# A change to a kernel

A Trainium2 kernel in raw Bass. Each change is traced through the code before it is run; then its result is given, and at the end why.

## The inputs

The reference program's inputs, by name, type and shape:

~~~text
x: float32 [64, 64, 256]
cond_512: float32 [64, 128]
itok_BxS_0_999: int32 [64, 64]
itok_BxS_0_4: int32 [64, 64]
cond_64: float32 [64, 64]
fside_Bx32_0: float32 [64, 32]
mask_BxS_ik0: int32 [64, 64]
L0_cond_down_project: float32 [256, 64]
L0_cond_down_gamma: float32 [128, 64]
L0_cond_down_beta: float32 [128, 64]
L0_cond_up_project: float32 [64, 256]
L0_cond_up_gamma: float32 [128, 256]
L0_cond_up_beta: float32 [128, 256]
L1_cond_W_dec: float32 [128, 7710]
L1_cond_b_dec: float32 [7710]
L1_cond_V: float32 [30, 256]
L2_cond_k_aff_w: float32 [256, 128]
L2_cond_k_aff_b: float32 [256]
L2_cond_k_w: float32 [256, 256]
L2_cond_k_b: float32 [256]
L2_cond_o_aff_w: float32 [256, 128]
L2_cond_o_aff_b: float32 [256]
L2_cond_o_w: float32 [256, 256]
L2_cond_o_b: float32 [256]
L3_cond_pw_g: float32 [250, 256]
L3_cond_pw_b: float32 [250, 256]
L3_cond_cp_g: float32 [5, 256]
L3_cond_cp_b: float32 [5, 256]
L3_cond_tm_g: float32 [5, 256]
L3_cond_tm_b: float32 [5, 256]
L3_cond_ms_g: float32 [3, 256]
L3_cond_ms_b: float32 [3, 256]
L3_cond_mem_W1: float32 [128, 256]
L3_cond_mem_b1: float32 [256]
L3_cond_mem_W2: float32 [256, 256]
L3_cond_mem_b2: float32 [256]
L3_cond_mem_g: float32 [256]
L3_cond_mem_be: float32 [256]
L3_cond_noi_W1: float32 [64, 256]
L3_cond_noi_b1: float32 [256]
L3_cond_noi_W2: float32 [256, 256]
L3_cond_noi_b2: float32 [256]
L3_cond_noi_g: float32 [256]
L3_cond_noi_be: float32 [256]
L3_cond_res_W1: float32 [32, 256]
L3_cond_res_b1: float32 [256]
L3_cond_res_W2: float32 [256, 256]
L3_cond_res_b2: float32 [256]
L3_cond_res_g: float32 [256]
L3_cond_res_be: float32 [256]
L3_cond_int_W1: float32 [1536, 256]
L3_cond_int_b1: float32 [256]
L3_cond_int_W2: float32 [256, 256]
L3_cond_int_b2: float32 [256]
L3_cond_int_g: float32 [256]
L3_cond_int_be: float32 [256]
L3_cond_aw: float32 [6]
~~~

## The kernel

This version passes the check below. Parts that the changes do not touch are left out, as marked.

~~~python
from contextlib import ExitStack
import concourse.bass as bass
from concourse import mybir
F32 = mybir.dt.float32
BF16 = mybir.dt.bfloat16
I32 = mybir.dt.int32
ALU = mybir.AluOpType
ACT = mybir.ActivationFunctionType
AX = mybir.AxisListType
B, S, D = 64, 64, 256
CB = 8
N = CB * S
NC = B // CB
NT = N // 128
NH, HD = 16, 16
H0 = 64
K1 = 30
NP = 3
TERMS = ((0, 0), (0, 1), (1, 0), (1, 1), (0, 2), (2, 0))
LN_EPS = 1e-5
DEMOD_EPS = 1e-8
SCALE = HD ** -0.5
QG = 16
MLPS = ("mem", "noi", "res")
def build(nc, t, out):
    ctx = ExitStack()
    with ctx:
        def sb(name, shape, dt=F32):
            return ctx.enter_context(nc.sbuf_tensor(name, shape, dt))
        def sem(name):
            return ctx.enter_context(nc.semaphore(name))
# ... lines 32 to 100 left out
        def flat(ap):
            return ap.rearrange("p a b -> p (a b)")
# ... lines 103 to 106 left out
        fsT = xnT[0:32, 0, 128:128 + B]
        dgam = xnT[:, 0, 192:256]
        dbet = xnT[:, 0, 256:320]
        bdec = xnT[:, 1, 0:60].rearrange("p (a k) -> p a k", a=2)
        bdec_last = xnT[0:K1, 1, 64:65]
        aw = xnT[:, 1, 72:78]
        awx = xnT[:, 1, 80:96]
        tabT = xnT[:, 1, 96:122].rearrange("p (a r) -> p a r", a=2)
        style2 = xnT[:, 1, 128:384].rearrange("p (l a b) -> p l a b", l=2, a=2)
        ugam = hnT[:, 0, 0:D]
        ubet = hnT[:, 0, D:2 * D]
        affT = hnT[:, 1, :].rearrange("p (l i) -> p l i", l=2)
        mw1 = {"mem": hid[:, 0, 0:D], "noi": hid[0:64, 0, D:2 * D], "res": hid[0:32, 1, 0:D]}
        ep_f32 = ep[:, :, :, :].rearrange("p a b c -> p (a b c)").bitcast(F32)
        mw2 = {"mem": tmp_o[:, 0, :].rearrange("p (k j) -> p k j", k=2),
               "noi": tmp_o[:, 1, :].rearrange("p (k j) -> p k j", k=2),
               "res": ep_f32[:, 0:2 * D].rearrange("p (k j) -> p k j", k=2)}
        sq = x1r[:, :, :].rearrange("p l (k o) -> p l k o", k=2)
        rows = flat(pwgb[0:B, :, :])[:, 0:6 * D].rearrange("p (r j) -> p r j", r=6)
        rows2 = h1[0:B, :, :]
        mx = ep_f32[:, 512:896].rearrange("p (m a b) -> p m a b", m=3, a=2)
        mth = ep_f32[:, 896:1280].rearrange("p (m a b) -> p m a b", m=3, a=2)
        mvec = xn[0:B, 0:3, :]
        mvT = flat(x1r[:, :, :])[:, 0:384].rearrange("p (m a b) -> p m a b", m=3, a=2)
        src5 = flat(x2T[0:5, :, :])
        src3 = flat(x2k[0:3, :, :])
        parts5 = flat(hid[0:5, :, :]).bitcast(BF16).rearrange("p (s c) -> p s c", s=2)
        parts5l = tT[0:5, 0, :].bitcast(BF16)
        parts3 = flat(hnT[0:3, :, :]).bitcast(BF16).rearrange("p (s c) -> p s c", s=2)
        parts3l = ind[0:3, :].bitcast(BF16)
        b2src = x2k[32:33, 0, :]
        b2p = flat(x2k[32:33, :, :])[:, D:D + 3 * D // 2].bitcast(BF16).rearrange("p (s c) -> p s c", s=3)
        pp = ctx.enter_context(nc.psum_tensor("pp", [128, 4 * 512], F32))
        ph = ctx.enter_context(nc.psum_tensor("ph", [128, 1024], F32))
        pk = ctx.enter_context(nc.psum_tensor("pk", [128, 1024], F32))
        P01, P23 = pp[:, 0:1024], pp[:, 1024:2048]
        P0, P1, P2 = pp[:, 0:512], pp[:, 512:1024], pp[:, 1024:1536]
        kx_dram = nc.dram_tensor("kx_dram", [CB, HD, NH, NP * S], BF16, kind="Internal").ap()
        av_dram = nc.dram_tensor("av_dram", [CB, NH, HD, S], F32, kind="Internal").ap()
        ex_dram = nc.dram_tensor("ex_dram", [CB, NH, NH, NP * S], BF16, kind="Internal").ap()
        u_dram = nc.dram_tensor("u_dram", [128, 2, B * 32], F32, kind="Internal").ap()
        x1_dram = nc.dram_tensor("x1_dram", [128, NC, 2 * N], F32, kind="Internal").ap()
        s_cond = sem("conditioning_loaded"); s_load = sem("layers_loaded"); s_late = sem("late_loads"); s_wdec = [sem("w_dec_half0"), sem("w_dec_half1")]
        s_const = sem("constants_set"); s_tab = sem("tables_moved"); s_zero = sem("bd_zeroed")
        s_settled = sem("settled")
        ps_par = sem("ps_params"); ps_u = sem("ps_u_parts"); ps_mh = sem("ps_mlp_hidden")
        ps_ss = sem("ps_demod_sums"); ps_h2 = sem("ps_mlp_out"); ps_vT = sem("ps_mlp_out_T"); ps_vec = sem("ps_vec")
        ps_tb = sem("ps_table_shifts")
        vs_par = sem("vs_params"); vs_sq = sem("vs_squares"); vs_ss = sem("vs_demod_sums"); vs_aw = sem("vs_aw")
        vs_w1 = sem("vs_w1_scaled"); vs_mlp = sem("vs_mlp_hidden"); vs_u = sem("vs_u"); d_usave = sem("u_saved")
        d_u = sem("u_chunk_loaded"); vs_mv = sem("vs_mlp_variance")
        vs_vec = sem("vs_mlp_out"); vs_vT = sem("vs_mlp_out_T"); vs_row = sem("vs_vec_rows")
        vs_parts = sem("vs_parts"); vs_seq = sem("vs_seq"); vs_last = sem("vs_setup_done")
        vs_last_u = sem("vs_u_last")
        as_aw = sem("as_aw_exp"); as_mx = sem("as_mlp_pre"); as_mth = sem("as_mlp_tanh")
        gs_dem = sem("gs_demod"); gs_rs = sem("gs_mlp_rstd"); g_pw = sem("g_pw_now")
        d_x = sem("x_loaded"); d_x1w = sem("x1_stored"); d_x1r = sem("x1_back"); d_kxw = sem("kx_stored")
        d_td = sem("keys_loaded"); d_bdk = sem("key_blocks_loaded"); d_v = sem("values_loaded")
        d_exw = sem("exp_stored"); d_bde = sem("exp_blocks_loaded"); d_ow = sem("av_stored"); d_or = sem("attnT_loaded")
        d_idx = sem("indices_loaded"); d_pw = [sem(f"pw_gathered{i}") for i in range(NT)]; d_out = sem("out_stored")
        p_xT = sem("p_xT"); p_down = sem("p_down"); p_db = sem("p_db"); p_up = sem("p_up"); p_ub = sem("p_ub")
        p_u = sem("p_u"); p_v1 = sem("p_v1"); p_kx = sem("p_kx"); p_g = sem("p_scores");
        p_av = sem("p_av"); p_o = sem("p_o"); p_x2k = sem("p_x2k"); p_xnT = sem("p_xnT"); p_tg = sem("p_tm_gain")
        p_sg = sem("p_ms_gain"); p_cg = sem("p_cp_gain"); p_hnT = sem("p_hnT"); p_hx = sem("p_hid_x")
        p_ht = sem("p_hid_t"); p_hs = sem("p_hid_s"); p_hid = sem("p_hid"); p_y = sem("p_y")
        a_xT = sem("a_xT"); a_act0 = sem("a_act0"); a_ex = sem("a_ex"); a_kp0 = sem("a_kp0");
        a_kp1 = sem("a_kp1"); a_ep0 = sem("a_ep0"); a_ep1 = sem("a_ep1")
        v_er = sem("v_ex_rest"); v_ep = sem("v_ex_parts"); v_kr = sem("v_kx_rest"); v_kp = sem("v_kx_parts")
        a_x2k = sem("a_x2k")
        a_xnT = sem("a_xnT"); a_hnT = sem("a_hnT"); a_th = sem("a_th")
        v_t1 = sem("v_t1"); v_row_in = sem("v_row_in"); v_t2 = sem("v_t2"); v_max = sem("v_max")
        v_dif = sem("v_dif"); v_row_mid = sem("v_row_mid"); v_up = sem("v_up"); v_x0a = sem("v_x0a")
        v_x0 = sem("v_x0"); v_u1 = sem("v_u1"); v_x1 = sem("v_x1"); v_ys = sem("v_ys"); v_kx = sem("v_kx")
        v_o = sem("v_o"); v_x2 = sem("v_x2"); v_bn = [sem(f"v_bn{i}") for i in range(3)]
        v_mv = [sem(f"v_mv{i}") for i in range(3)]; v_xn = sem("v_xn"); v_h1a = sem("v_h1a"); v_h1 = sem("v_h1")
        v_hn = sem("v_hn"); v_tT = sem("v_tT"); v_sT = sem("v_sT"); v_hT = sem("v_hT"); v_hid = sem("v_hid")
        v_rz = sem("v_rz"); v_av = sem("v_av"); v_yn = sem("v_yn"); v_yg = sem("v_yg")
        g_oh = sem("g_onehot"); g_ind = sem("g_ind"); g_ao = sem("g_ao")
        g_ve = [sem(f"g_ve{i}") for i in range(3)]; g_rs = [sem(f"g_rstd{i}") for i in range(3)]
        g_x2b = sem("g_x2b"); g_y = sem("g_y")
        def after(eng, s, c, n=1):
            if isinstance(c, int) and c < 0:
                return
            eng.wait_ge(s, (c + 1) * n)
        def settled(eng):
            eng.sem_inc(s_settled, 1)
        def per_batch(ap, rows_, c):
            return ap[:, bass.ds(c * CB, CB)].unsqueeze(2).to_broadcast([rows_, CB, S])
        def per_batch2(ap, c):
            return ap[:, :, bass.ds(c * CB, CB)].unsqueeze(3).to_broadcast([128, 2, CB, S])
        def by_batch(ap):
            return ap.rearrange("p (b s) -> p b s", s=S)
        def by_batch2(ap):
            return ap.rearrange("p a (b s) -> p a b s", s=S)
        def halves(ap):
            return ap.rearrange("p (a n) -> p a n", a=2)
        def first(c):
            return isinstance(c, int) and c == 0
        def stages(step, eng, networks=None, small_tables=None):
            step(0, None, None, None)
            if networks:
                networks()
            step(1, 0, None, None)
            if small_tables:
                small_tables()
            step(2, 1, 0, None)
            with eng.Fori(3, NC - 1) as i:
                step(i, i - 1, i - 2, i - 3)
            step(NC - 1, NC - 2, NC - 3, NC - 4)
            step(None, NC - 1, NC - 2, NC - 3)
            step(None, None, NC - 1, NC - 2)
            step(None, None, None, NC - 1)
        block = ctx.enter_context(nc.Block())
        cond_loads = (
            (condT, t["condT"]), (dgam, t["dgam"]), (dbet, t["dbet"]), (ugam, t["ugam"]), (ubet, t["ubet"]),
            (affT[:, 0, :], t["kaffT"]), (affT[:, 1, :], t["oaffT"]), (cols[:, :], t["cols"]),
            (bdec_last, t["bdec_last"]), (ident[:, :], t["ident"]))
        layer_loads = (
            (batch_eye[:, :], t["batch_eye"]), (w_down[:, :, 0:H0], t["down"]), (bdec, t["bdec"]),
            (w_up[:, 0:D], t["up"]), (kwT[:, :, :], t["kwT"]), (owT[:, :, :], t["owT"]), (v1[:, :], t["V"]))
        late_loads = (
            (c64T, t["c64T"]), (fsT, t["fsT"]), (aw, t["aw"].broadcast_to([128, 6])),
            (mw1["mem"], t["mem_W1"]), (mw1["noi"], t["noi_W1"]), (mw1["res"], t["res_W1"]),
            (mw2["mem"], t["mem_W2"]), (mw2["noi"], t["noi_W2"]), (mw2["res"], t["res_W2"]),
            (rows, t["rows"][0:1, 0:6, :].broadcast_to([B, 6, D])),
            (rows2, t["rows"][0:1, 6:10, :].broadcast_to([B, 4, D])),
            (w1[:, :, :], t["w1"]), (w2[:, :, :], t["w2"]), (tabT, t["tabT"]),
            (src5[:, 0:D], t["cp_g"]), (src5[:, D:2 * D], t["tm_g"]), (src3[:, 2 * D:3 * D], t["ms_g"]),
            (b2src, t["b2"]), (pw_idx[:, :], t["pw_idx"]), (rowclass[:, :], t["rowclass"]),
            (last_gb[:, :, :], t["last_gb"].broadcast_to([128, 2, D])))
        COND, LAYERS, LATE = 16 * len(cond_loads), 16 * len(layer_loads), 16 * len(late_loads)
        @block.sync
        def _(sp):
            for dst, src in cond_loads:
                sp.dma_start(dst, src).then_inc(s_cond, 16)
            sp.dma_start(xin[:, :, :], t["x"][:, 0:NT, :]).then_inc(d_x, 16)
            for f in range(2):
                sp.dma_start(w_dec[:, :, 128 * f:128 + f * (D - 127)],
                             t["w_dec"][:, :, 128 * f:128 + f * (D - 127)]).then_inc(s_wdec[f], 16)
            for dst, src in layer_loads:
                sp.dma_start(dst, src).then_inc(s_load, 16)
            for dst, src in late_loads:
                sp.dma_start(dst, src).then_inc(s_late, 16)
            sp.wait_ge(s_const, 12)
            for i in range(4):
                sp.wait_ge(vs_u, 4 * (i // 2) + 4)
                sp.dma_start(u_dram[:, i // 2, 1024 * (i % 2):1024 * (i % 2) + 1024], u_pieces[i]
                             ).then_inc(d_usave, 16)
            sp.wait_ge(d_usave, 64)
            def small_tables():
                sp.wait_ge(vs_parts, 1)
                for s in range(3):
                    sp.dma_start(tables[5 * s:5 * s + 5, :], parts5[:, s, :] if s < 2 else parts5l
                                 ).then_inc(s_tab, 16)
                    sp.dma_start(tables[15 + 3 * s:18 + 3 * s, :], parts3[:, s, :] if s < 2 else parts3l
                                 ).then_inc(s_tab, 16)
                    sp.dma_start(b2_parts[s:s + 1, :], b2p[:, s, :]).then_inc(s_tab, 16)
            def step(a, b, d, e):
                if a is not None:
                    after(sp, p_u, a - 1)
                    sp.dma_start(u_chunk[:, :, :, :].rearrange("p i b k -> p i (b k)"),
                                 u_dram[:, :, bass.ds(a * CB * 32, CB * 32)]).then_inc(d_u, 16)
                if d is not None:
                    after(sp, d_x1w, d, 16)
                    after(sp, v_x2, d - 1, 2)
                    sp.dma_start(x1r[:, :, :].rearrange("p a n -> p (a n)"),
                                 x1_dram[:, bass.ds(d, 1), :].rearrange("p c n -> p (c n)")).then_inc(d_x1r, 16)
                if a is not None and not (isinstance(a, int) and a == NC - 1):
                    after(sp, p_xT, a)
                    sp.dma_start(xin[:, :, :], t["x"][:, bass.ds((a + 1) * NT, NT), :]).then_inc(d_x, 16)
                if b is not None:
                    after(sp, v_ep, b, 2)
                    settled(sp)
                    after(sp, d_bde, b - 1, 128)
                    sp.dma_start(ex_dram.rearrange("b h j s -> (b h) j s"), ep[:, :, :, :].rearrange("p j c s -> p j (c s)")
                                 ).then_inc(d_exw, 16)
                    after(sp, d_exw, b, 16)
                    for q in range(CB):
                        r = slice(16 * q, 16 * q + 16)
                        sp.dma_start(bd[r, r, :, :].rearrange("j h c s -> j h (c s)"),
                                     ex_dram[q].rearrange("h j s -> j h s")).then_inc(d_bde, 16)
                    after(sp, g_oh, b - 1)
                    sp.dma_start(idx_rows[0:15, :], t["c_idx"][0:1, bass.ds(b * N, N)].broadcast_to([15, N])
                                 ).then_inc(d_idx, 16)
                    sp.dma_start(idx_rows[15:24, :], t["m_idx"][0:1, bass.ds(b * N, N)].broadcast_to([9, N])
                                 ).then_inc(d_idx, 16)
                if a is not None:
                    after(sp, v_x1, a)
                    sp.dma_start(x1_dram[:, bass.ds(a, 1), :].rearrange("p c n -> p (c n)"),
                                 x1[:, :, :].rearrange("p a n -> p (a n)")).then_inc(d_x1w, 16)
                    after(sp, v_kp, a)
                    settled(sp)
                    after(sp, d_v, a - 1, 128)
                    for f in range(2):
                        sp.dma_start(kx_dram[:, 8 * f:8 * f + 8, :, :].rearrange("b d h s -> (d h) b s"),
                                     kp[:, f, :, :, :].rearrange("p b c s -> p b (c s)")).then_inc(d_kxw, 16)
                    after(sp, d_kxw, a, 32)
                    after(sp, p_g, a - 1)
                    after(sp, d_bdk, a - 1, 128)
                    sp.dma_start(td[:, :, :, :].rearrange("p h c s -> p h (c s)"), kx_dram.rearrange("b d h s -> (b d) h s")).then_inc(d_td, 16)
                    after(sp, p_av, a - 1, 4)
                    if first(a):
                        sp.wait_ge(s_zero, 1)
                    for q in range(CB):
                        r = slice(16 * q, 16 * q + 16)
                        sp.dma_start(bd[r, r, :, :].rearrange("p h c s -> p h (c s)"),
                                     kx_dram[q].rearrange("d h s -> d h s")).then_inc(d_bdk, 16)
                if b is not None:
                    after(sp, v_av, b, 4)
                    settled(sp)
                    after(sp, d_or, b - 1, 32)
                    sp.dma_start(av_dram.rearrange("b h d s -> (b h) d s"), av[:, :, :]).then_inc(d_ow, 16)
                if b is not None:
                    after(sp, d_ow, b, 16)
                    after(sp, p_o, b - 1)
                    for f in range(2):
                        sp.dma_start(attnT[:, f, :].rearrange("p (b s) -> p b s", s=S),
                                     av_dram[:, 8 * f:8 * f + 8, :, :].rearrange("b h d s -> (h d) b s")
                                     ).then_inc(d_or, 16)
                if a is not None:
                    for q in range(CB):
                        sp.dma_start(vt[16 * q:16 * q + 16, 0:HD, :, :].rearrange("p d c s -> p d (c s)"),
                                     kx_dram[q].rearrange("d h s -> h d s")).then_inc(d_v, 16)
            stages(step, sp, small_tables=small_tables)
            sp.wait_ge(d_out, 16 * NC)
            sp.wait_ge(d_x1w, 16 * NC)
            sp.wait_ge(d_kxw, 32 * NC)
            sp.wait_ge(d_ow, 16 * NC)
            sp.wait_ge(d_exw, 16 * NC)
        @block.gpsimd
        def _(gp):
            gp.memset(neghalf[:, :], -0.5).then_inc(s_const, 1)
            gp.memset(w_down[:, :, H0:128], 1.0).then_inc(s_const, 1)
            gp.memset(w_up[:, D:D + H0], 1.0).then_inc(s_const, 1)
            gp.memset(ones3[:, :], 1.0).then_inc(s_const, 1)
            gp.memset(vt[:, HD:HD + 1, 0:1, :], 1.0).then_inc(s_const, 1)
            gp.memset(vt[:, HD:HD + 1, 1:NP, :], 0.0).then_inc(s_const, 1)
            gp.memset(src5[:, 2 * D:3 * D], 0.0).then_inc(s_const, 1)
            gp.memset(src3[:, 0:2 * D], 0.0).then_inc(s_const, 1)
            for i in range(4):
                gp.memset(u_piece[i][:, :, K1:32], 0.0).then_inc(s_const, 1)
            gp.wait_ge(s_const, 12)
            def networks():
                gp.wait_ge(vs_mv, 1)
                gp.tensor_tensor(rstd[0:B, 0, 0:3], ve[0:B, 0, 0:3], neghalf[0:B, 0:3], ALU.pow).then_inc(gs_rs, 1)
            def rsqrt(i, c):
                after(gp, v_mv[i], c, NT)
                settled(gp)
                gp.tensor_scalar(ve[:, i, :], mv[:, i, :, 1], LN_EPS, None, ALU.add).then_inc(g_ve[i], 1)
                after(gp, g_ve[i], c)
                gp.tensor_tensor(rstd[:, i, :], ve[:, i, :], neghalf[:, 0:NT], ALU.pow).then_inc(g_rs[i], 1)
            def step(a, b, d, e):
                if e is not None:
                    rsqrt(2, e)
                if d is not None:
                    after(gp, d_or, d, 32)
                    gp.tensor_tensor(by_batch2(attnT[:, :, :]), by_batch2(attnT[:, :, :]),
                                     per_batch2(style[:, 1, :, :], d), ALU.mult).then_inc(g_ao, 1)
                    after(gp, d_idx, d, 32)
                    after(gp, p_hs, d - 1)
                    after(gp, p_cg, d - 1)
                    settled(gp)
                    gp.tensor_scalar(onehot[:, :], idx_rows[:, :], rowclass[0:24, :], None, ALU.is_equal
                                     ).then_inc(g_oh, 1)
                    if first(d):
                        gp.wait_ge(s_tab, 9 * 16)
                    gp.tensor_copy(by_batch(ind[:, :]), per_batch(batch_eye[0:B, :], B, d)).then_inc(g_ind, 1)
                if e is not None:
                    after(gp, v_yg, e)
                    after(gp, g_x2b, e)
                    gp.tensor_tensor(yn[:, :, :], yn[:, :, :], x2k[:, :, :], ALU.add).then_inc(g_y, 1)
                    after(gp, g_y, e)
                    gp.dma_start(out[:, bass.ds(e * NT, NT), :], yn[:, :, :]).then_inc(d_out, 16)
                if d is not None:
                    rsqrt(0, d)
                if a is not None:
                    if first(a):
                        gp.wait_ge(vs_ss, 1)
                    q = demod[:, :, :, bass.ds(a * CB, CB)]
                    gp.tensor_tensor(q, q, neghalf[:, 0:4 * CB].rearrange("p (l a b) -> p l a b", l=2, a=2), ALU.pow
                                     ).then_inc(gs_dem, 1)
                    if first(a):
                        gp.wait_ge(ps_u, 4)
                        gp.memset(bd_f32, 0.0).then_inc(s_zero, 1)
                if d is not None:
                    after(gp, v_xn, d, NT)
                    gp.tensor_tensor(x2k[:, :, :], x2k[:, :, :],
                                     last_gb[:, 1:2, :].to_broadcast([128, NT, D]), ALU.add).then_inc(g_x2b, 1)
                if b is not None:
                    if first(b):
                        gp.wait_ge(vs_mv, 1)
                        gp.wait_ge(vs_vec, 1)
                        gp.wait_ge(s_late, LATE)
                    after(gp, v_h1, b - 1)
                    for j in range(NT):
                        after(gp, d_pw[j], b - 1, 16)
                    gp.tensor_copy(pw_now[:, :], pw_idx[:, bass.ds(b * NT, NT)]).then_inc(g_pw, 1)
                    after(gp, g_pw, b)
                    settled(gp)
                    for j in range(NT):
                        gp.indirect_dma_start(pwgb[:, j, :], None, t["pw_gb"],
                                              bass.IndirectOffsetOnAxis(ap=pw_now[:, j:j + 1], axis=0)
                                              ).then_inc(d_pw[j], 16)
                if d is not None:
                    rsqrt(1, d)
            stages(step, gp, networks=networks)
        @block.tensor
        def _(pe):
            mm, tr = pe.matmul, pe.transpose
            pe.wait_ge(s_cond, COND)
            mm(ph[0:H0, 0:64], dgam, condT, start=True, stop=True)
            mm(ph[64:128, 64:128], condT, dbet, start=True, stop=True)
            for a in range(2):
                mm(ph[:, 128 + 64 * a:192 + 64 * a], ugam[:, 128 * a:128 * a + 128], condT, start=True, stop=True)
            for l in range(2):
                for a in range(2):
                    q = 256 + 64 * (2 * l + a)
                    mm(ph[:, q:q + 64], affT[:, l, 128 * a:128 * a + 128], condT, start=True, stop=True)
            mm(ph[64:128, 576:832], condT, ubet, start=True, stop=True).then_inc(ps_par, 1)
            def first_factor(i):
                bank, ks = (pk, range(0, 16)) if i % 2 == 0 else (ph, range(16, K1))
                pe.wait_ge(s_wdec[i // 2], 16)
                if i == 1:
                    pe.wait_ge(vs_par, 1)
                if i >= 2:
                    pe.wait_ge(vs_u, 2 * i - 2)
                for n, k in enumerate(ks):
                    ins = mm(bank[:, 64 * n:64 * n + 64], w_dec[:, k, 128 * (i // 2):128 * (i // 2) + 128], condT,
                             start=True, stop=True)
                if i == 3:
                    ins = mm(ph[0:K1, 896:960], w_dec[:, :, D], condT, start=True, stop=True)
                ins.then_inc(ps_u, 1)
            def demod_sums():
                pe.wait_ge(vs_sq, 2)
                pe.wait_ge(vs_u, 6)
                for l in range(2):
                    for a in range(2):
                        q = 64 * (2 * l + a)
                        for k in range(2):
                            ins = mm(pk[:, q:q + 64], sq[:, l, k, 128 * a:128 * a + 128], style2[:, l, k, :],
                                     start=(k == 0), stop=(k == 1))
                ins.then_inc(ps_ss, 1)
            def networks_hidden():
                pe.wait_ge(s_late, LATE)
                pe.wait_ge(vs_ss, 1)
                for m, (name, s) in enumerate(zip(MLPS, (condT, c64T, fsT))):
                    for a in range(2):
                        q = 64 * (2 * m + a)
                        ins = mm(pk[:, q:q + 64], mw1[name][:, 128 * a:128 * a + 128], s, start=True, stop=True)
                ins.then_inc(ps_mh, 1)
            def networks_out():
                pe.wait_ge(vs_mlp, 1)
                pe.wait_ge(vs_u, 8)
                for m, name in enumerate(MLPS):
                    for k in range(2):
                        ins = mm(ph[0:B, 256 * m:256 * m + 256], mx[:, m, k, :], mw2[name][:, k, :],
                                 start=(k == 0), stop=(k == 1))
                ins.then_inc(ps_h2, 1)
            def small_tables():
                pe.wait_ge(vs_vec, 1)
                for m in range(3):
                    for a in range(2):
                        q = 64 * (2 * m + a)
                        ins = tr(ph[:, q:q + 64], mvec[:, m, 128 * a:128 * a + 128], ident[0:B, 0:B])
                ins.then_inc(ps_vT, 1)
                pe.wait_ge(vs_vT, 1)
                pe.wait_ge(vs_w1, 1)
                for n, (lo, hi, blk) in enumerate(((0, 5, 0), (5, 10, 2))):
                    for k in range(2):
                        mm(ph[0:5, 0:D], tabT[:, k, lo:hi], w1[:, blk + k, :],
                           start=(n == 0 and k == 0), stop=(n == 1 and k == 1))
                for k in range(2):
                    ins = mm(ph[0:3, D:2 * D], tabT[:, k, 10:13], w1[:, 10 + k, :], start=(k == 0), stop=(k == 1))
                ins.then_inc(ps_tb, 1)
                for m in range(3):
                    for k in range(2):
                        ins = mm(ph[0:B, 512:768], mvT[:, m, k, :], w1[:, 4 + 2 * m + k, :],
                                 start=(m == 0 and k == 0), stop=(m == 2 and k == 1))
                ins.then_inc(ps_vec, 1)
            def proj(dst, w, x, s):
                for o in range(2):
                    for k in range(2):
                        ins = mm(dst[:, 512 * o:512 * o + 512], w[:, k, 128 * o:128 * o + 128], x[:, k, :],
                                 start=(k == 0), stop=(k == 1))
                ins.then_inc(s, 1)
            def scores(g0, g1, b):
                for g in range(g0, g1):
                    for n, (p, q) in enumerate(TERMS):
                        ins = mm(pk[:, NH * g:NH * g + NH], bd[:, :, p, g], td[:, :, q, g],
                                 start=(n == 0), stop=(n == len(TERMS) - 1))
                if g1 == S:
                    ins.then_inc(p_g, 1)
            def down_shift(a):
                after(pe, v_row_in, a)
                settled(pe)
                mm(P1[0:H0, :], db_rows[64:128, :], row_in, start=True, stop=True).then_inc(p_db, 1)
            def gain(dst, col, s):
                for o in range(2):
                    q = col + 128 * o
                    ins = mm(dst[:, 512 * o:512 * o + 512], tables[:, q:q + 128], onehot[:, :], start=True, stop=True)
                ins.then_inc(s, 1)
            def hidden(k0, x, s, start=False, stop=False, between=None):
                for o in range(2):
                    for k in range(2):
                        ins = mm(ph[:, 512 * o:512 * o + 512], w1[:, k0 + k, 128 * o:128 * o + 128], x[:, k, :],
                                 start=start and k == 0, stop=stop and k == 1, skip_group_check=True)
                    if o == 0 and between:
                        between()
                ins.then_inc(s, 1)
            def turn(dst, src, s):
                for j in range(NT):
                    for f in range(2):
                        q = 512 * f + 128 * j
                        ins = tr(dst[:, q:q + 128], src[:, j, 128 * f:128 * f + 128], ident[:, :])
                ins.then_inc(s, 1)
            def values(q, b):
# ... lines 523 to 535 left out
                ins.then_inc(p_av, 1)
            def step(a, b, d, e):
                if a is not None:
                    after(pe, d_x, a, 16)
# ... lines 540 to 598 left out
                if d is not None:
                    after(pe, g_ao, d)
                    after(pe, v_yn, d - 1, NT)
                    if first(d):
                        pe.wait_ge(vs_row, 1)
                    proj(ph, owT, attnT, p_o)
                if a is not None and b is not None:
# ... lines 606 to 630 left out
                if d is not None:
                    if first(d):
                        pe.wait_ge(s_tab, 9 * 16)
                        pe.wait_ge(vs_last, 1)
                    after(pe, v_o, d)
                    hidden(4, x2T, p_hx, start=True)
                if a is not None:
# ... lines 638 to 642 left out
                    if first(b):
                        small_tables()
                if d is not None:
                    after(pe, g_oh, d)
# ... lines 647 to 692 left out
                if b is not None:
                    values(3, b)
            stages(step, pe)
        @block.scalar
        def _(act):
            fn = act.activation
            def networks():
                act.wait_ge(vs_aw, 2)
                fn(awx[:, 0:6], aw, ACT.Exp).then_inc(as_aw, 1)
                act.wait_ge(ps_mh, 1)
                for m in range(3):
                    for a in range(2):
                        q = 64 * (2 * m + a)
                        fn(mx[:, m, a, :], pk[:, q:q + 64], ACT.Identity, bias=cols[:, 8 + 2 * m + a:9 + 2 * m + a]
                           ).then_inc(as_mx, 1)
                act.wait_ge(as_mx, 6)
                fn(mth, mx, ACT.Tanh, scale=0.5).then_inc(as_mth, 1)
            def step(a, b, d, e):
                if a is not None:
                    after(act, p_xT, a)
# ... lines 713 to 723 left out
                if first(a):
                    networks()
                if b is not None:
                    for f in range(2):
# ... lines 728 to 754 left out
                if d is not None:
                    after(act, p_hnT, d)
                    after(act, p_hid, d - 1)
                    fn(hnT[:, :, :], halves(P23), ACT.Copy).then_inc(a_hnT, 1)
            stages(step, act)
        @block.vector
        def _(ve_):
            tt, ts, stt, cp = ve_.tensor_tensor, ve_.tensor_scalar, ve_.scalar_tensor_tensor, ve_.tensor_copy
            seq = [0]
            def ordered(ins):
                seq[0] += 1
                ins.then_inc(vs_seq, 1)
                ve_.wait_ge(vs_seq, seq[0])
            ve_.wait_ge(s_cond, COND)
            ve_.wait_ge(ps_par, 1)
            cp(dg[:, :], ph[0:H0, 0:64])
            cp(db_rows[64:128, :], ph[64:128, 64:128])
            cp(ug[:, :, :], ph[:, 128:256].rearrange("p (a b) -> p a b", a=2))
            for l in range(2):
                for a in range(2):
                    q = 256 + 64 * (2 * l + a)
                    ts(style[:, l, a, :], ph[:, q:q + 64], cols[:, 4 * l + a:4 * l + a + 1], None, ALU.add)
            cp(ub_rows[64:128, :], ph[64:128, 576:832]).then_inc(vs_par, 1)
            ve_.wait_ge(vs_par, 1)
            tt(style2, style[:, :, :, :], style[:, :, :, :], ALU.mult).then_inc(vs_sq, 1)
            ve_.wait_ge(s_load, LAYERS)
            def first_factor(i):
                bank, k0, k1 = (pk, 0, 16) if i % 2 == 0 else (ph, 16, K1)
                ve_.wait_ge(ps_u, i + 1)
                src = bank[:, 0:64 * (k1 - k0)].rearrange("p (k b) -> p b k", b=B)
                for j in range(2):
                    tt(u_piece[2 * (i // 2) + j][:, :, k0:k1], src[:, 32 * j:32 * j + 32, :],
                       bdec[:, i // 2, k0:k1].unsqueeze(1).to_broadcast([128, 32, k1 - k0]), ALU.add
                       ).then_inc(vs_u, 1)
            def last_feature():
                ts(u_last[:, :], ph[0:K1, 896:960], bdec_last, None, ALU.add).then_inc(vs_last_u, 1)
                ve_.wait_ge(vs_last_u, 1)
            def squares():
                tt(sq[:, 0, :, :], kwT[:, :, :], kwT[:, :, :], ALU.mult)
                tt(sq[:, 1, :, :], owT[:, :, :], owT[:, :, :], ALU.mult).then_inc(vs_sq, 1)
            def demod_sums():
                ve_.wait_ge(ps_ss, 1)
                ts(demod[:, :, :, :], pk[:, 0:256].rearrange("p (l a b) -> p l a b", l=2, a=2), DEMOD_EPS, None,
                   ALU.add).then_inc(vs_ss, 1)
            def networks_hidden():
                ve_.wait_ge(s_late, LATE)
                ordered(ve_.tensor_reduce(awx[:, 8:9], aw, AX.X, ALU.max))
                ts(aw, aw, awx[:, 8:9], None, ALU.subtract).then_inc(vs_aw, 2)
                ve_.wait_ge(as_aw, 1)
                ordered(ve_.reduce_sum(awx[:, 9:10], awx[:, 0:6], AX.X))
                ordered(ve_.reciprocal(awx[:, 10:11], awx[:, 9:10]))
                ordered(ts(awx[:, 0:6], awx[:, 0:6], awx[:, 10:11], None, ALU.mult))
                ve_.wait_ge(as_mth, 1)
                ordered(stt(mx, mth, 1.0, mx, ALU.add, ALU.mult))
                ts(mx, mx, 0.5, None, ALU.mult).then_inc(vs_mlp, 1)
                for m in range(6):
                    ts(w1[:, 2 * m:2 * m + 2, :], w1[:, 2 * m:2 * m + 2, :], awx[:, m:m + 1], None, ALU.mult)
                ts(w2[:, :, :], w2[:, :, :], 0.5, None, ALU.mult).then_inc(vs_w1, 1)
            def networks_moments():
                ve_.wait_ge(ps_h2, 1)
                ordered(tt(mvec, ph[0:B, 0:768].rearrange("p (m j) -> p m j", m=3), rows[:, 0:3, :], ALU.add))
                for m in range(3):
                    ordered(ve_.bn_stats(stats[0:B, 0, m, :], mvec[:, m, :]))
                for m in range(3):
                    ordered(ve_.bn_aggr(mv[0:B, 0, m, :], stats[0:B, 0, m, :]))
                ts(ve[0:B, 0, 0:3], mv[0:B, 0, 0:3, 1], LN_EPS, None, ALU.add).then_inc(vs_mv, 1)
            def networks_norm():
                ve_.wait_ge(gs_rs, 1)
                for m in range(3):
                    ordered(ts(mvec[:, m, :], mvec[:, m, :], mv[0:B, 0, m, 0:1], rstd[0:B, 0, m:m + 1],
                               ALU.subtract, ALU.mult))
                ordered(tt(mvec, mvec, rows[:, 3:6, :], ALU.mult))
                tt(mvec, mvec, rows2[:, 0:3, :], ALU.add).then_inc(vs_vec, 1)
            def small_tables():
                ve_.wait_ge(ps_vT, 1)
                cp(mvT, ph[:, 0:384].rearrange("p (m a b) -> p m a b", m=3, a=2)).then_inc(vs_vT, 1)
                ve_.wait_ge(ps_vec, 1)
                tt(vec_rows[:, :], ph[0:B, 512:768], rows2[:, 3, :], ALU.add)
                cp(src5[:, 3 * D:4 * D], ph[0:5, 0:D])
                cp(src3[:, 3 * D:4 * D], ph[0:3, D:2 * D]).then_inc(vs_row, 1)
                ve_.wait_ge(vs_row, 1)
                work = ((src5, (parts5[:, 0, :], parts5[:, 1, :], parts5l)),
                        (src3, (parts3[:, 0, :], parts3[:, 1, :], parts3l)),
                        (b2src, (b2p[:, 0, :], b2p[:, 1, :], b2p[:, 2, :])))
                for s in range(3):
                    for src, dst in work:
                        ordered(cp(dst[s], src))
                    for src, dst in work:
                        if s < 2:
                            ordered(tt(src, src, dst[s], ALU.subtract))
                ve_.nop().then_inc(vs_parts, 1)
                ordered(tt(w1[:, 4:6, :], w1[:, 4:6, :], w1[:, 6:8, :], ALU.add))
                tt(w1[:, 4:6, :], w1[:, 4:6, :], w1[:, 8:10, :], ALU.add).then_inc(vs_last, 1)
            def moments(i, src, c):
                for j in range(NT):
                    ve_.bn_stats(stats[:, i, j, :], src[:, j, :]).then_inc(v_bn[i], 1)
                after(ve_, v_bn[i], c, NT)
                settled(ve_)
                for j in range(NT):
                    ve_.bn_aggr(mv[:, i, j, :], stats[:, i, j, :]).then_inc(v_mv[i], 1)
            def normalise(i, dst, src, c, s):
                after(ve_, v_mv[i], c, NT)
                after(ve_, g_rs[i], c)
                for j in range(NT):
                    ts(dst[:, j, :], src[:, j, :], mv[:, i, j, 0:1], rstd[:, i, j:j + 1], ALU.subtract, ALU.mult
                       ).then_inc(s, 1)
            def quotients(q, b):
                ve_.wait_ge(p_av, 4 * b + q + 1)
                if q == 0:
                    after(ve_, d_ow, b - 1, 16)
                pkq = pk[:, 512 * (q % 2):512 * (q % 2) + (HD + 1) * QG].rearrange("p (s e) -> p e s", e=HD + 1)
                ve_.reciprocal(rz[:, q, :], pkq[:, HD, :]).then_inc(v_rz, 1)
                ve_.wait_ge(v_rz, 4 * b + q + 1)
                tt(av[:, :, QG * q:QG * q + QG], pkq[:, 0:HD, :],
                   rz[:, q:q + 1, :].to_broadcast([128, HD, QG]), ALU.mult).then_inc(v_av, 1)
            def shifted_scores(b):
                after(ve_, p_g, b)
                ve_.tensor_reduce(rowmax[:, :], pk[:, :].rearrange("p (s h) -> p s h", h=NH), AX.X, ALU.max
                                  ).then_inc(v_max, 1)
                after(ve_, v_max, b)
                for f in range(2):
                    h = slice(8 * f, 8 * f + 8)
                    tt(ex[:, h, :].rearrange("p h s -> p s h"),
                       pk[:, :].rearrange("p (s h) -> p s h", h=NH)[:, :, h],
                       rowmax[:, :].unsqueeze(2).to_broadcast([128, S, 8]), ALU.subtract).then_inc(v_dif, 1)
            def exponential_parts(b):
                for f in range(2):
                    h = slice(8 * f, 8 * f + 8)
                    ve_.wait_ge(a_ep0, 2 * b + f + 1)
                    tt(ex[:, h, :], ex[:, h, :], ep[:, h, 0, :], ALU.subtract).then_inc(v_er, 1)
                for f in range(2):
                    h = slice(8 * f, 8 * f + 8)
                    ve_.wait_ge(a_ep1, 2 * b + f + 1)
                    tt(ep[:, h, 2, :], ex[:, h, :], ep[:, h, 1, :], ALU.subtract).then_inc(v_ep, 1)
            def step(a, b, d, e):
                if first(a):
                    first_factor(0)
                if e is not None:
                    after(ve_, a_th, e)
                    after(ve_, p_y, e - 1)
                    stt(hid[:, :, :], th[:, :, :], 1.0, halves(ph[:, :]), ALU.add, ALU.mult).then_inc(v_hid, 1)
                if a is not None:
                    after(ve_, p_down, a)
# ... lines 898 to 967 left out
                if a is not None:
# ... lines 969 to 974 left out
                    if first(b):
                        small_tables()
                if d is not None:
                    for j in range(NT):
                        after(ve_, d_pw[j], d, 16)
                    after(ve_, d_out, d - 1, 16)
                    after(ve_, v_xn, d, NT)
# ... lines 982 to 998 left out
                if a is not None:
                    after(ve_, a_kp0, a, 2)
                    for f in range(2):
                        stt(by_batch(kx[:, f, :]), by_batch(kx[:, f, :]), cols[:, 2 + f:3 + f], kp[:, f, :, 0, :],
                            ALU.add, ALU.subtract).then_inc(v_kr, 1)
                if d is not None:
                    after(ve_, p_sg, d)
                    after(ve_, v_tT, d)
                    tt(xnT[:, :, :], xnT[:, :, :], halves(P23), ALU.mult).then_inc(v_sT, 1)
                if a is not None:
                    after(ve_, a_kp1, a)
                    tt(kp[:, :, :, 2, :], by_batch2(kx[:, :, :]), kp[:, :, :, 1, :], ALU.subtract).then_inc(v_kp, 1)
                    if first(a):
                        networks_moments()
# ... lines 1013 to 1023 left out
                if b is not None:
                    quotients(3, b)
            stages(step, ve_)
def kernel(**inputs):
    import numpy as np
# ... lines 1029 to 1039 left out
    rowclass[0:15, 0] = np.tile(np.arange(5), 3)
    rowclass[15:24, 0] = np.tile(np.arange(3), 3)
    arrays = {
        "x": g["x"].reshape(NC * NT, 128, D).transpose(1, 0, 2),
        "ident": np.eye(128, dtype=f),
        "batch_eye": np.tile(np.eye(B, dtype=f), (2, 1)),
# ... lines 1046 to 1068 left out
    t = {k: nc.dram_tensor("in_" + k, list(v.shape), mybir.dt.from_np(v.dtype), kind="ExternalInput").ap()
         for k, v in arrays.items()}
    out = nc.dram_tensor("out", [B * S, D], F32, kind="ExternalOutput").ap()
# ... lines 1072 to 1075 left out
~~~

## The check

Each version is built for the chip and then run in the instruction-level simulator with its race detector on. The run must end, and the outputs must be finite and agree with the reference within bounds. A version can fail by a data race, a semaphore race, a deadlock, NaN or inf, wrong values, a read of memory that it has not written, or a refusal by the build. The simulator fills memory that was never written with NaN and refuses most reads of bytes that still belong to an earlier tile. The race detector takes semaphore waits and drains, with what follows from them, as order. Queue order serves between TensorE's matmuls and transposes, except in the row-tile case below; on another engine it does not order a compute instruction's write after an earlier compute instruction's read, whatever the distance. It also counts as data races, when nothing orders them, two engines on one PSUM bank and 32-partition quadrant, reads included; two matmuls from different row tiles of one tiling mode into one bank and quadrant; and two Pool instructions in which different Q7 cores both read or both write the same 16 partitions, the cores being counted from each operand's start partition. A wait on an engine's compute instruction covers its earlier compute instructions. Most reads of SBUF or PSUM bytes last written under another tensor's name are refused, padding included.

## Change 1, to the kernel above

~~~diff
--- before.py
+++ after.py
@@ -156,7 +156,7 @@
         vs_w1 = sem("vs_w1_scaled"); vs_mlp = sem("vs_mlp_hidden"); vs_u = sem("vs_u"); d_usave = sem("u_saved")
         d_u = sem("u_chunk_loaded"); vs_mv = sem("vs_mlp_variance")
         vs_vec = sem("vs_mlp_out"); vs_vT = sem("vs_mlp_out_T"); vs_row = sem("vs_vec_rows")
-        vs_parts = sem("vs_parts"); vs_seq = sem("vs_seq"); vs_last = sem("vs_setup_done")
+        gs_parts = sem("gs_parts"); vs_seq = sem("vs_seq"); vs_last = sem("vs_setup_done")
         vs_last_u = sem("vs_u_last")
         as_aw = sem("as_aw_exp"); as_mx = sem("as_mlp_pre"); as_mth = sem("as_mlp_tanh")
         gs_dem = sem("gs_demod"); gs_rs = sem("gs_mlp_rstd"); g_pw = sem("g_pw_now")
@@ -254,7 +254,7 @@
                              ).then_inc(d_usave, 16)
             sp.wait_ge(d_usave, 64)
             def small_tables():
-                sp.wait_ge(vs_parts, 1)
+                sp.wait_ge(gs_parts, 15)
                 for s in range(3):
                     sp.dma_start(tables[5 * s:5 * s + 5, :], parts5[:, s, :] if s < 2 else parts5l
                                  ).then_inc(s_tab, 16)
@@ -349,6 +349,22 @@
             def networks():
                 gp.wait_ge(vs_mv, 1)
                 gp.tensor_tensor(rstd[0:B, 0, 0:3], ve[0:B, 0, 0:3], neghalf[0:B, 0:3], ALU.pow).then_inc(gs_rs, 1)
+            def small_tables():
+                done = 0
+                gp.wait_ge(vs_row, 1)
+                work = ((src5, (parts5[:, 0, :], parts5[:, 1, :], parts5l)),
+                        (src3, (parts3[:, 0, :], parts3[:, 1, :], parts3l)),
+                        (b2src, (b2p[:, 0, :], b2p[:, 1, :], b2p[:, 2, :])))
+                for s in range(3):
+                    for src, dst in work:
+                        gp.tensor_copy(dst[s], src).then_inc(gs_parts, 1)
+                    done += 3
+                    gp.wait_ge(gs_parts, done)
+                    if s < 2:
+                        for src, dst in work:
+                            gp.tensor_tensor(src, src, dst[s], ALU.subtract).then_inc(gs_parts, 1)
+                        done += 3
+                        gp.wait_ge(gs_parts, done)
             def rsqrt(i, c):
                 after(gp, v_mv[i], c, NT)
                 settled(gp)
@@ -409,7 +425,7 @@
                                               ).then_inc(d_pw[j], 16)
                 if d is not None:
                     rsqrt(1, d)
-            stages(step, gp, networks=networks)
+            stages(step, gp, networks=networks, small_tables=small_tables)
         @block.tensor
         def _(pe):
             mm, tr = pe.matmul, pe.transpose
@@ -832,17 +848,6 @@
                 tt(vec_rows[:, :], ph[0:B, 512:768], rows2[:, 3, :], ALU.add)
                 cp(src5[:, 3 * D:4 * D], ph[0:5, 0:D])
                 cp(src3[:, 3 * D:4 * D], ph[0:3, D:2 * D]).then_inc(vs_row, 1)
-                ve_.wait_ge(vs_row, 1)
-                work = ((src5, (parts5[:, 0, :], parts5[:, 1, :], parts5l)),
-                        (src3, (parts3[:, 0, :], parts3[:, 1, :], parts3l)),
-                        (b2src, (b2p[:, 0, :], b2p[:, 1, :], b2p[:, 2, :])))
-                for s in range(3):
-                    for src, dst in work:
-                        ordered(cp(dst[s], src))
-                    for src, dst in work:
-                        if s < 2:
-                            ordered(tt(src, src, dst[s], ALU.subtract))
-                ve_.nop().then_inc(vs_parts, 1)
                 ordered(tt(w1[:, 4:6, :], w1[:, 4:6, :], w1[:, 6:8, :], ALU.add))
                 tt(w1[:, 4:6, :], w1[:, 4:6, :], w1[:, 8:10, :], ALU.add).then_inc(vs_last, 1)
             def moments(i, src, c):
~~~

### Trace

1. The hunks.
- Hunk 1: semaphore `vs_parts` is replaced by `gs_parts`; the number of semaphores is unchanged.
- Hunk 2: the sync `small_tables` waits `gs_parts >= 15` before the nine DMAs on `s_tab`.
- Hunk 3: a new gpsimd `small_tables` waits `vs_row >= 1`, then splits `src5`, `src3`, `b2src` into bf16 parts `parts5`, `parts5l`, `parts3`, `parts3l`, `b2p`.
- Hunk 4: gpsimd runs it between `step(1, 0, None, None)` and `step(2, 1, 0, None)`.
- Hunk 5: the vector loop goes, with `ve_.wait_ge(vs_row, 1)`, fifteen `ordered` waits and the `nop`.

The bodies of `step` on tensor, scalar and vector are partly left out; only printed lines are used below.

2. Count of `gs_parts`. s=0: three copies, wait 3; three subtractions, wait 6. s=1: waits 9 and 12. s=2: three copies, wait 15. Total 15, equal to the sync wait. Each wait asks for every increment issued so far, from one engine, so no other set of increments meets it. The function runs once, outside `Fori`.

3. Legality. All operands are in SBUF (`x2T`, `x2k`, `hid`, `hnT`, `tT`, `ind`), none in PSUM. Shapes: `src5` is used up to column `4 * D` = 1024; `hid[0:5]` as bf16 gives 2048 elements, two parts of 1024; `tT[0:5, 0, :]` gives 1024; `b2p` is 384 fp32 = 3 × 256 bf16 against `b2src` of 256. Starts are partitions 0, 0 and 32, equal for input and output. Whether the builder accepts an fp32 minus bf16 `tensor_tensor` on gpsimd, the Trainium skill does not say; this stays open.

4. Writers before the first read. `src5[:, 0:2D]`, `src3[:, 2D:3D]`, `b2src` come from `late_loads`; gpsimd has passed `gp.wait_ge(s_late, LATE)` under `first(b)` in step 1. The zero columns are its own memsets, covered by `gp.wait_ge(s_const, 12)`. Columns `3D:4D` are vector copies, covered by `vs_row`, whose increment sits on the last copy and covers the earlier ones. Every byte is written under the name it is read by.

5. Q7 cores. The Trainium skill, page "GPSIMD Engine Reference", warns that consecutive Pool instructions are no barrier between cores. Within a group of three, `src5` (partitions 0-4) and `src3` (0-2) both start at 0 and fall to core 0. `b2src` lies in partition 32, the block 32-47, which the other two do not touch. `src3` and `b2src` share `x2k` on partitions 0-2 and 32. Between groups stands a full `gs_parts` wait, which orders copy, subtraction and the next copy. The neighbours (`pw_now` copy, followed by `after(gp, g_pw, b)`; the `attnT` multiply) use other tensors.

6. Earlier users of the destinations. `hid` held `mw1`, `hnT` held `ugam`, `ubet`, `affT`, all read by setup matmuls. Vector incremented `vs_row` after `ve_.wait_ge(ps_vec, 1)`, a matmul later than those; gpsimd inherits that order through `vs_row`.

7. Can the new waits close a cycle? `vs_row` is raised in vector step 1 after `ps_vec`, raised in tensor step 1. Gpsimd waits for it only after its own step 1, and sync waits for `gs_parts` after its step 1. Nothing in step 1 of any engine can need step-2 work of gpsimd or sync, since the chunk numbers waited on there are at most a=1, b=0 on the printed lines. `gp.wait_ge(s_tab, 9 * 16)` comes in step 2, after the splitting. No cycle appears.

8. Waits lost on vector. The two `w1[:, 4:6, :]` additions now follow the `vs_row` copy without a wait. They overwrite columns that the matmuls on `w1[:, 4 + 2 * m + k, :]` read; `ve_.wait_ge(ps_vec, 1)` covers those. The earlier vector scaling of `w1` ended in `vs_w1`, which tensor waited on before `ps_vec`. The `ordered` on the first addition then waits on an instruction later than the copies, so `vec_rows`, `src5`, `src3` are complete for everything after it. Both the `seq` counter and the increments shrink by fifteen together.

9. Later writers of the aliased tensors in step 2 (d=0). Before the change, the reads of `src5`, `src3`, `b2src` were finished on vector ahead of its step 2. Now they finish on gpsimd, so each first writer needs a path from `gs_parts`.
- `x2T`: its writer is left out. It is consumed by `hidden(4, x2T, p_hx, ...)` after `v_o`, and `v_o` stands for the output of `proj(ph, owT, attnT, p_o)`. That projection is preceded by `after(pe, g_ao, d)`. `g_ao` is raised by the gpsimd multiply in step 2, issued after `gp.wait_ge(gs_parts, done)` with `done` = 15. So `p_o` >= 1 follows all fifteen instructions, and any write made from the projection's result follows them too.
- `x2k`: the printed gpsimd write `x2k + last_gb` comes after the same wait. The fill from `p_x2k`/`a_x2k` is left out; `pe.wait_ge(vs_row, 1)` and `g_ao` stand ahead of it on the tensor queue if it derives from the projection.
- `ind`: written after `gp.wait_ge(s_tab, 9 * 16)`, so after the DMA read of `parts3l`.
- `hnT`: written after `p_hnT`; `hid` at e=0 after `a_th`; `tT`'s writer is left out. Tensor passes `pe.wait_ge(s_tab, 9 * 16)` at `first(d)` before `hidden(4, ...)`, and `s_tab` follows `gs_parts >= 15`.

10. Could step 1 on another engine write these tensors while gpsimd splits? Gpsimd starts after `vs_row`, while vector still finishes step 1 and begins step 2. The printed work with a and b writes, among others, `kx`, `kp`, `ex`, `ep`, `av`, `rz`, `bd`, `td`, `vt`. `networks_moments` writes `mvec`, `stats`, `mv`, `ve`. None of them is among the six tensors of step 3; the printed per-chunk writes of those stand only under d and e.

11. Values. The arithmetic is the same three-term split: part = bf16(src), src -= part. Any rounding mode of the first two copies is taken up by the exact fp32 remainder. The readers of `tables` and `b2_parts` stay behind `s_tab` = 144.

12. Sync wait. The Trainium skill, page "PSUM — Partial Sum Buffer", states that an increment on a trailing nop is no completion signal; the new increments sit on the engine instructions themselves, so 15 means all parts are written.

13. Weighing. Counts agree, no cycle was found, all bytes read have ordered writers. The riskiest new access is the gpsimd read and update of `src5` in `x2T` against the first per-chunk write of `x2T`; it is closed by `after(pe, g_ao, d)` ahead of `proj(ph, owT, attnT, p_o)`. Remaining doubts, in order: a refusal of the mixed-dtype gpsimd subtraction at build, then a race on a writer in the omitted lines. Neither follows from the printed code, so the version is expected to pass.

Verdict before the run: it passes the check (chance of passing: 80 in 100).

### Result

The version failed with a data race.

~~~text
RaceCondition: Serialization hazard (Pool instruction with Q7 core 2 reading SBUF partitions 32-47 then Pool instruction with Q7 core 0 reading SBUF partitions 32-47): the earlier instruction completes at semaphore $152 >= 16 and engine Pool has only waited for $152 >= 0 when the current instruction issues; two Q7 cores both reading, or both writing, the same 16 SBUF partitions at the same time can corrupt data and hang the Pool engine (seen on trn2 hardware). Make the Pool engine wait for the earlier instruction's completion before it issues the current one.
Earlier instruction:
I-487 :  PL DMACopy out=[dt.float32@pwgb_set:[[2048, 128], [1, 512]]] in=[dt.float32@in_pw_gb_set:[[512, 250], [1, 512]], dt.int32@pw_now_set:[[4, 128], [1, 1]], R[Pool_last_index_485]] queue=qPoolDynamic mode=Copy oob_is_err=True cce_op=AluOpType.bypass single_packet=False ant_dge_precooked=False  update:S[pw_gathered0]+=16
Current instruction:
I-500 :  PL TensorCopy out=[dt.bfloat16@x2k_set+66048:[[2048, 1], [1, 256]]] in=[dt.float32@x2k_set+32768:[[1024, 1], [1, 256]]]  update:S[gs_parts]++1
~~~

## Trying a fix

The message pairs two Pool reads of partitions 32-47. The earlier, I-487, is the indirect gather for j=0: its `pw_now` indices span 128 partitions, so core 2 serves 32-47. The current one, I-500, is the first `b2src` copy. That operand starts at partition 32 and cores are counted from the start, so core 0 reads there. The gather raises `pw_gathered0` by 16, but Pool has waited only for 0. `vs_row` and `g_pw` do not cover gathers issued in step 1 with b=0. The change set this off with `gp.tensor_copy(dst[s], src)` on `b2src`. All four gathers have the same slip. A repair can wait for the completion of each, on its own semaphore; the head of gpsimd `small_tables` covers every later `b2src` access and keeps the split on Pool.

~~~diff
--- before.py
+++ after.py
@@ -353,4 +353,6 @@
                 done = 0
                 gp.wait_ge(vs_row, 1)
+                for j in range(NT):
+                    gp.wait_ge(d_pw[j], 16)
                 work = ((src5, (parts5[:, 0, :], parts5[:, 1, :], parts5l)),
                         (src3, (parts3[:, 0, :], parts3[:, 1, :], parts3l)),
~~~

Each gather has one increment of 16 by then, and the next gathers are issued later on Pool, so the counts are exact. The gathers wait for nothing after their issue, so no cycle is added. Pool work before them is covered by `g_pw`, and the split ends with a wait for 15. The remaining risk is a hidden race with a left-out step 2 writer of `x2T`, `x2k` or `tT`; the printed gates make that unlikely. Chance of passing: 84 in 100.

The patched version passed the check.

The run confirms that the first gather's wait was missing and shows no second fault in the simulator; the patched version was not run on a chip. The patch cures the fault with real order. All four waits went in together, so the need for the other three was not tested alone. It gives up the overlap of the gathers with the first `src5` and `src3` copies; by the rule the waits could stand just before the first `b2src` copy, a placement that was not run.

## Why change 1 failed

The rule is the check's: different Q7 cores must not both read, or both write, the same 16 partitions in two Pool instructions when nothing orders them. In the original kernel the gathers stood too, but every printed Pool compute operand starts at partition 0, so each block keeps its core. By the message the hazard can corrupt data and hang Pool on trn2, so a chip is at risk too.

The trace in hindsight. Step 5 went wrong: "The neighbours (`pw_now` copy, followed by `after(gp, g_pw, b)`; the `attnT` multiply) use other tensors." The instructions directly before `small_tables` are the four `gp.indirect_dma_start` calls printed after that copy, and no step visited them. The sentence also closed on tensor names, although the rule goes by core and partition block.

The step placed `b2src` in block 32-47 but compared it only with `src5` and `src3`, and never named its core. The gpsimd code of the failing version waits on `d_pw[j]` for these gathers only in the next `b` block, which is in step 2 of the pipeline.

Step 13 therefore named the wrong riskiest access. The counts in steps 2 and 8 hold (9 copies + 6 subtractions = 15). The two doubts of step 13 concern lines that the patched version keeps, and neither was met in the simulator.

To carry over. When work moves to gpsimd and an operand of it, or of the Pool work around it, does not start at partition 0, list the Pool instructions before and after it that nothing orders against it, Pool-issued indirect DMAs included. Compare reads with reads and writes with writes by Q7 core and 16-partition block, not by tensor name.
